# A change to a kernel

A Trainium2 kernel in Tile for eight cores. Each change is traced through the code before it is run; then its result is given, and at the end why.

## The inputs

From the reference program:

~~~python
kernel_name = 'mk_decoder_postln_d1_seqx_r4_0f1b91'
~~~

The reference program's inputs, by name, type and shape, before any split over the cores:

~~~text
x: bfloat16 [16, 256, 512]
ctx_2048: bfloat16 [16, 256, 512]
L0_attn_Wq: bfloat16 [512, 2048]
L0_attn_bq: bfloat16 [2048]
L0_attn_Wk: bfloat16 [512, 512]
L0_attn_bk: bfloat16 [512]
L0_attn_Wv: bfloat16 [512, 512]
L0_attn_bv: bfloat16 [512]
L0_attn_Wo: bfloat16 [2048, 512]
L0_attn_bo: bfloat16 [512]
L0_xattn_w: bfloat16 [512]
L0_xattn_u: bfloat16 [512]
L0_ffn_W: bfloat16 [512, 512]
L0_ffn_bias: bfloat16 [512]
L0_ffn_rw1: bfloat16 [64, 512]
L0_ffn_rb1: bfloat16 [64]
L0_ffn_rw2: bfloat16 [32, 64]
L0_ffn_rb2: bfloat16 [32]
L0_ffn_A: bfloat16 [16, 16, 512]
L0_ffn_B: bfloat16 [16, 512, 16]
L0_ffn_gates: bfloat16 [16]
~~~

## The kernel

This version passes the check below.

~~~python
import numpy as np
import ml_dtypes
import concourse.bass as bass
from concourse import mybir
from concourse.kernels.custom_comms.mesh import tile_mesh_allgather_device
BF = mybir.dt.bfloat16
F = mybir.dt.float32
U32 = mybir.dt.uint32
A = mybir.ActivationFunctionType
OP = mybir.AluOpType
RG = [list(range(8))]
SH = ("core_a", "core_b", "hbm")
H, HKV, D, G = 16, 4, 128, 4
SCALE = 0.25
EPS = 1e-5
SAFE = 2.0 ** 60
def input_shard_spec():
    return {"x": (SH, None, None), "ctx_2048": (SH, None, None)}
def _consts():
    d = np.arange(128)
    eye = np.eye(128)
    rot = np.zeros((128, 128))
    rot[d[0::2], d[1::2]] = -1.0
    rot[d[1::2], d[0::2]] = 1.0
    theta = 1.0 / 10000.0 ** (np.arange(0, 128, 2, dtype=np.float64) / 128)
    ang = np.arange(256)[None, :] * np.repeat(theta, 2)[:, None]
    sgn = np.where(d % 2 == 0, -1.0, 1.0)[:, None]
    e0 = np.zeros((128, 128))
    e0[0, :] = 1.0
    iota = np.broadcast_to(np.repeat(np.arange(16), 16)[None, :], (128, 256))
    return np.concatenate([eye, rot.T, e0, np.cos(ang), np.sin(ang), sgn * np.sin(ang), iota],
                          axis=1).astype(ml_dtypes.bfloat16)
def kernel(tc, ins, outs):
    nc = tc.nc
    V, S, T, P, SY = nc.vector, nc.scalar, nc.tensor, nc.gpsimd, nc.sync
    with tc.sbuf_pool(name="cst", bufs=1) as cs, tc.sbuf_pool(name="wk", bufs=2) as wk, \
            tc.sbuf_pool(name="act", bufs=3) as ac, \
            tc.psum_pool(name="mm", bufs=3) as pm, tc.psum_pool(name="po", bufs=2) as po, \
            tc.psum_pool(name="tp", bufs=2) as tpp, tc.psum_pool(name="ch", bufs=1) as pch:
        S.preload_act_table_set("natural_log_exp_and_others")
        warm = cs.tile([128, 512], BF, name="warm")
        V.memset(warm[:], 0.0)
        csa = cs.tile([128, 384], BF, name="csa")
        csb = cs.tile([128, 1024], BF, name="csb")
        tabs = nc.inline_tensor(_consts(), name="tables")
        xT = cs.tile([128, 4, 512], BF, name="xT")
        SY.dma_start_transpose(out=xT[:], in_=ins["x"][:].flatten_outer_dims())
        wk_s = cs.tile([128, 4, 512], BF, tag="sA", name="wk_s")
        SY.dma_start(out=wk_s[:], in_=ins["L0_attn_Wk"][:].rearrange("(n p) c -> p n c", p=128))
        SY.dma_start(out=csa[:], in_=tabs[:, 0:384])
        vec = cs.tile([32, 128], BF, name="vec")
        P.memset(vec[:], 0.0)
        P.dma_start(out=vec[16:20, :], in_=ins["L0_attn_bk"][:].rearrange("(h d) -> h d", d=128))
        P.dma_start(out=vec[0:16, :], in_=ins["L0_attn_bq"][:].rearrange("(h d) -> h d", d=128))
        P.dma_start(out=vec[20:24, :], in_=ins["L0_xattn_w"][:].rearrange("(h d) -> h d", d=128))
        P.dma_start(out=vec[24:28, :], in_=ins["L0_xattn_u"][:].rearrange("(h d) -> h d", d=128))
        P.dma_start(out=vec[28:29, 0:64], in_=ins["L0_ffn_rb1"][:].unsqueeze(0))
        SY.dma_start(out=csb[:], in_=tabs[:, 384:1408])
        wv_s = cs.tile([128, 4, 512], BF, tag="sB", name="wv_s")
        SY.dma_start(out=wv_s[:], in_=ins["L0_attn_Wv"][:].rearrange("(n p) c -> p n c", p=128))
        rowb = cs.tile([128, 3, 512], BF, name="rowb")
        V.memset(rowb[:], 0.0)
        for i, n in enumerate(("L0_attn_bv", "L0_attn_bo", "L0_ffn_bias")):
            P.dma_start(out=rowb[0:1, i, :], in_=ins[n][:].unsqueeze(0))
        rw2 = cs.tile([32, 64], BF, name="rw2")
        P.dma_start(out=rw2[:], in_=ins["L0_ffn_rw2"][:])
        rg = cs.tile([128, 2, 16], BF, name="rg")
        P.dma_start(out=rg[64:65, 0, :], in_=ins["L0_ffn_rb2"][0:16].unsqueeze(0))
        P.dma_start(out=rg[64:65, 1, :], in_=ins["L0_ffn_gates"][:].unsqueeze(0))
        wq_s = cs.tile([128, 4, 4, 512], BF, tag="bA", name="wq_s")
        for g in range(4):
            SY.dma_start(out=wq_s[:, g], in_=ins["L0_attn_Wq"][:, g * 512:(g + 1) * 512].rearrange("(n p) c -> p n c", p=128))
        wo_s = cs.tile([128, 16, 512], BF, tag="bB", name="wo_s")
        xn = cs.tile([128, 4, 512], BF, name="xn")
        vT = cs.tile([128, 4, 512], BF, name="vT")
        wT = cs.tile([128, 4, 512], BF, name="wT")
        aT = cs.tile([128, 4, 256], BF, name="aT")
        r1T = cs.tile([128, 4, 64], BF, name="r1T")
        bsb = cs.tile([128, 16, 4, 16], BF, name="bsb")
        def wo_load(q):
            SY.dma_start(out=wo_s[:, q * 4:(q + 1) * 4, :], in_=ins["L0_attn_Wo"][q * 512:(q + 1) * 512, :].rearrange("(n p) c -> p n c", p=128))
        def late_loads(k):
            if k == 0:
                wo_load(1)
            elif k == 1:
                wo_load(2)
                wo_load(3)
            elif k == 2:
                SY.dma_start(out=xn[:], in_=ins["x"][:].flatten_outer_dims().rearrange("(n p) c -> p n c", p=128))
                SY.dma_start_transpose(out=vT[:], in_=ins["ctx_2048"][:].flatten_outer_dims())
            elif k == 3:
                SY.dma_start_transpose(out=wT[:], in_=ins["L0_ffn_W"][:])
                SY.dma_start_transpose(out=r1T[:], in_=ins["L0_ffn_rw1"][:])
            elif k == 4:
                SY.dma_start_transpose(out=aT[:], in_=ins["L0_ffn_A"][:].flatten_outer_dims())
                SY.dma_start(out=bsb[:], in_=ins["L0_ffn_B"][:].rearrange("e (p j) r -> p e j r", j=4))
        wo_load(0)
        eye, rotT, e0 = (csa[:, i * 128:(i + 1) * 128] for i in range(3))
        cosb, sinb, sgnb = (csb[:, 256 * i:256 * (i + 1)] for i in range(3))
        iota = csb[:, 768:1024]
        def rep(tab, n):
            return tab.unsqueeze(1).to_broadcast([128, n, 256])
        def mm(shape=(128, 512), dt=F):
            return pm.tile(list(shape), dt, tag="mm", name="mm")
        def ch(shape=(128, 512), dt=F):
            return pch.tile(list(shape), dt, tag="ch", name="ch")
        wp = mm()
        for i in range(10):
            T.matmul(wp[:], lhsT=warm[:, 0:128], rhs=warm[:], start=(i == 0), stop=(i == 9))
        epst = cs.tile([128, 1], F, name="epst")
        V.memset(epst[:], EPS)
        vp = tpp.tile([128, 32], BF, tag="tp", name="vp")
        T.transpose(vp[:], vec[:], eye[0:32, 0:32])
        vc = cs.tile([128, 32], F, name="vc")
        V.tensor_copy(out=vc[:], in_=vp[:])
        cn = cs.tile([128, 4], F, name="cn")
        V.tensor_tensor(out=cn[:], in0=vc[:, 20:24], in1=vc[:, 24:28], op=OP.add)
        V.tensor_scalar(out=cn[:], in0=cn[:], scalar1=-1.0, scalar2=None, op0=OP.mult)
        kr = cs.tile([128, 4, 512], BF, name="kr")
        kcs = {}
        def kproj(j):
            p = mm()
            for c in range(4):
                T.matmul(p[:], lhsT=wk_s[:, c, j * 128:(j + 1) * 128], rhs=xT[:, c, :], start=(c == 0), stop=(c == 3))
            kb = ac.tile([128, 2, 256], BF, tag="kb", name="kb", bufs=2)
            S.activation(out=kb[:], in_=p[:].rearrange("p (b t) -> p b t", b=2), func=A.Identity, bias=vc[:, 16 + j:17 + j])
            kc = ac.tile([128, 2, 256], BF, tag="kc", name="kc", bufs=3)
            ks = ac.tile([128, 2, 256], BF, tag="ks", name="ks", bufs=3)
            V.tensor_tensor(out=kc[:], in0=kb[:], in1=rep(cosb, 2), op=OP.mult)
            V.tensor_tensor(out=ks[:], in0=kb[:], in1=rep(sinb, 2), op=OP.mult)
            kcs[j] = kc, ks
        def krope(j):
            kc, ks = kcs[j]
            p1 = mm()
            T.matmul(p1[:], lhsT=eye, rhs=kc[:].rearrange("p b t -> p (b t)"), start=True, stop=False)
            T.matmul(p1[:], lhsT=rotT, rhs=ks[:].rearrange("p b t -> p (b t)"), start=False, stop=True)
            V.tensor_copy(out=kr[:, j, :], in_=p1[:])
        va = cs.tile([128, 4, 4, 130], BF, name="va")
        P.memset(va[:, :, :, 128:130], 1.0)
        def vproj(tt):
            p = mm()
            for c in range(4):
                T.matmul(p[:], lhsT=xT[:, c, tt * 128:(tt + 1) * 128], rhs=wv_s[:, c, :], start=(c == 0), stop=False)
            T.matmul(p[:], lhsT=e0, rhs=rowb[:, 0, :], start=False, stop=True)
            S.activation(out=va[:, tt, :, 0:128], in_=p[:].rearrange("p (j d) -> p j d", j=4), func=A.Copy)
        bp = cs.tile([128, 2, 128, 4], BF, name="bp")
        r2 = cs.tile([128, 16], BF, name="r2")
        hs = [cs.tile([128, 128], BF, name=f"hs{k}") for k in range(2)]
        def prep_ffn():
            for hf in range(2):
                tp = tpp.tile([128, 4, 128], BF, tag="tp", name="tpB")
                for o4 in range(4):
                    src = wk.tile([128, 128], BF, tag="bsrc", name="bsrc")
                    P.tensor_copy(out=src[:].rearrange("p (e r) -> p e r", r=16), in_=bsb[:, hf * 8:(hf + 1) * 8, o4, :])
                    T.transpose(tp[:, o4, :], src[:], eye)
                S.activation(out=bp[:, hf].rearrange("p a j -> p j a"), in_=tp[:], func=A.Copy)
            tp = tpp.tile([64, 32], BF, tag="tp", name="tpR")
            T.transpose(tp[:], rw2[:], eye[0:32, 0:32])
            P.memset(r2[64:128, :], 0.0)
            V.tensor_copy(out=r2[0:64, :], in_=tp[:, 0:16])
            V.tensor_tensor(out=r2[64:65, :], in0=rg[64:65, 0, :], in1=rg[64:65, 1, :], op=OP.add)
            for k in range(2):
                P.memset(hs[k][64:128, :], 0.0)
                P.memset(hs[k][64:65, :], 1.0)
        qr = [cs.tile([128, 4, 4, 256], BF, name=f"qr{b}") for b in range(2)]
        mark = {}
        def qproj(b, g):
            qb = ac.tile([128, 4, 256], BF, tag="qb", name="qb")
            qw = ac.tile([128, 4, 256], BF, tag="qw", name="qw")
            for jp in range(2):
                p = mm((128, 2, 256))
                for jj in range(2):
                    j = jp * 2 + jj
                    for c in range(4):
                        T.matmul(p[:, jj, :], lhsT=wq_s[:, g, c, j * 128:(j + 1) * 128], rhs=xT[:, c, b * 256:(b + 1) * 256],
                                 start=(c == 0), stop=(c == 3))
                    S.activation(out=qb[:, j, :], in_=p[:, jj, :], func=A.Identity, bias=vc[:, g * 4 + j:g * 4 + j + 1])
            SY.dma_start(out=qw[0:128:2], in_=qb[1:128:2])
            last = SY.dma_start(out=qw[1:128:2], in_=qb[0:128:2])
            with tc.issue_after(last.ins):
                late_loads(b * 4 + g)
            V.tensor_tensor(out=qr[b][:, g], in0=qb[:], in1=rep(cosb, 4), op=OP.mult)
            V.tensor_tensor(out=qw[:], in0=qw[:], in1=rep(sgnb, 4), op=OP.mult)
            mark[b, g] = V.tensor_tensor(out=qr[b][:, g], in0=qr[b][:, g], in1=qw[:], op=OP.add).ins
        on = [cs.tile([128, 4, 4, 128], BF, name=f"on{tt}") for tt in range(4)]
        rl = cs.tile([128, 2, 4, 2, 4], F, name="rl")
        def attn(b, g):
            P0 = ac.tile([128, 4, 256], BF, tag="P0", name="P0", bufs=2)
            P1 = ac.tile([128, 4, 128], BF, tag="P1", name="P1", bufs=2)
            q = qr[b][:, g]
            s0 = b * 256
            for jp in range(2):
                p = mm((128, 2, 256))
                for jj in range(2):
                    T.matmul(p[:, jj], lhsT=kr[:, jp * 2 + jj, s0:s0 + 128], rhs=q[:, jp * 2 + jj, :], start=True, stop=True)
                S.activation(out=P0[:, jp * 2:jp * 2 + 2, :], in_=p[:], func=A.Exp, scale=SCALE)
            P.affine_select(out=P0[:, :, 0:128], in_=P0[:, :, 0:128], pattern=[[0, 4], [1, 128]], compare_op=OP.is_ge, fill=0.0, base=0, channel_multiplier=-1)
            p = mm((128, 4, 128))
            for j in range(4):
                T.matmul(p[:, j], lhsT=kr[:, j, s0 + 128:s0 + 256], rhs=q[:, j, 128:256], start=True, stop=True)
            S.activation(out=P1[:], in_=p[:], func=A.Exp, scale=SCALE)
            P.affine_select(out=P1[:], in_=P1[:], pattern=[[0, 4], [1, 128]], compare_op=OP.is_ge, fill=0.0, base=0, channel_multiplier=-1)
            for th in range(2):
                for jp in range(2):
                    o = po.tile([128, 2, 256], F, tag="o", name="o")
                    for jj in range(2):
                        j = jp * 2 + jj
                        T.matmul(o[:, jj, 0:129], lhsT=P0[:, j, th * 128:(th + 1) * 128], rhs=va[:, b * 2, j, 0:129], start=True, stop=(th == 0))
                        if th == 1:
                            T.matmul(o[:, jj, 0:129], lhsT=P1[:, j, :], rhs=va[:, b * 2 + 1, j, 0:129], start=False, stop=True)
                    r = rl[:, b, g, th, jp * 2:jp * 2 + 2]
                    V.reciprocal(r, o[:, :, 128])
                    V.tensor_tensor(out=on[b * 2 + th][:, g, jp * 2:jp * 2 + 2, :], in0=o[:, :, 0:128],
                                    in1=r.unsqueeze(2).to_broadcast([128, 2, 128]), op=OP.mult)
        def slow_attn(b, g):
            q = qr[b][:, g]
            for th in range(2):
                tt, ns = b * 2 + th, th + 1
                ss = ac.tile([128, 4, 256], F, tag="ss", name="ss", bufs=1)
                for st in range(ns):
                    p = mm((128, 4, 128))
                    for j in range(4):
                        s0 = b * 256 + st * 128
                        T.matmul(p[:, j], lhsT=q[:, j, th * 128:(th + 1) * 128], rhs=kr[:, j, s0:s0 + 128], start=True, stop=True)
                    S.activation(out=ss[:, :, st * 128:(st + 1) * 128], in_=p[:], func=A.Copy, scale=SCALE)
                diag = ss[:, :, th * 128:(th + 1) * 128]
                P.affine_select(out=diag, in_=diag, pattern=[[0, 4], [-1, 128]], compare_op=OP.is_ge, fill=-1e30, base=0, channel_multiplier=1)
                mx = ac.tile([128, 4], F, tag="mx", name="mx", bufs=1)
                V.tensor_reduce(out=mx[:], in_=ss[:, :, 0:ns * 128], axis=mybir.AxisListType.X, op=OP.max)
                V.tensor_tensor(out=ss[:, :, 0:ns * 128], in0=ss[:, :, 0:ns * 128],
                                in1=mx[:].unsqueeze(2).to_broadcast([128, 4, ns * 128]), op=OP.subtract)
                pn = ac.tile([128, 4, 256], BF, tag="P0", name="pn", bufs=2)
                S.activation(out=pn[:, :, 0:ns * 128], in_=ss[:, :, 0:ns * 128], func=A.Exp)
                pt = ac.tile([128, 2, 4, 128], BF, tag="qb", name="pt")
                for st in range(ns):
                    tp = tpp.tile([128, 4, 128], BF, tag="tp", name="tps")
                    for j in range(4):
                        T.transpose(tp[:, j, :], pn[:, j, st * 128:(st + 1) * 128], eye)
                    V.tensor_copy(out=pt[:, st], in_=tp[:])
                for jp in range(2):
                    o = po.tile([128, 2, 256], F, tag="o", name="os")
                    for jj in range(2):
                        j = jp * 2 + jj
                        for st in range(ns):
                            T.matmul(o[:, jj, 0:129], lhsT=pt[:, st, j, :], rhs=va[:, b * 2 + st, j, 0:129], start=(st == 0), stop=(st == ns - 1))
                    r = ac.tile([128, 2], F, tag="rs", name="rs", bufs=1)
                    V.reciprocal(r[:], o[:, :, 128])
                    V.tensor_tensor(out=on[tt][:, g, jp * 2:jp * 2 + 2, :], in0=o[:, :, 0:128],
                                    in1=r[:].unsqueeze(2).to_broadcast([128, 2, 128]), op=OP.mult)
        def softmax_flag():
            flat = rl[:].rearrange("p a b c d -> p (a b c d)")
            ex = wk.tile([128, 2], F, tag="ex", name="ex")
            V.tensor_reduce(out=ex[:, 0:1], in_=flat, axis=mybir.AxisListType.X, op=OP.max)
            V.tensor_reduce(out=ex[:, 1:2], in_=flat, axis=mybir.AxisListType.X, op=OP.min)
            bad = wk.tile([128, 2], BF, tag="bad", name="bad")
            V.tensor_scalar(out=bad[:, 0:1], in0=ex[:, 0:1], scalar1=SAFE, scalar2=None, op0=OP.is_gt)
            V.tensor_scalar(out=bad[:, 1:2], in0=ex[:, 1:2], scalar1=1.0 / SAFE, scalar2=None, op0=OP.is_lt)
            pf = ch((1, 2))
            T.matmul(pf[:], lhsT=va[:, 0, 0, 128:129], rhs=bad[:], start=True, stop=True)
            fl = wk.tile([1, 1], F, tag="fl", name="fl")
            V.tensor_reduce(out=fl[:], in_=pf[:], axis=mybir.AxisListType.X, op=OP.add)
            fi = wk.tile([1, 1], mybir.dt.int32, tag="flag", name="flag")
            V.tensor_copy(out=fi[:], in_=fl[:])
            return nc.values_load(fi[0:1, 0:1], min_val=0, max_val=256)
        def ln(ps, out, fast=False):
            st = wk.tile([128, 6], F, tag="st", name="st")
            mv = wk.tile([128, 2], F, tag="mv", name="mv")
            V.bn_stats(out=st[:], in_=ps)
            V.bn_aggr(out=mv[:], in_=st[:])
            lv = wk.tile([128, 1], F, tag="lv", name="lv")
            S.activation(out=lv[:], in_=mv[:, 1:2], func=A.Ln, bias=epst[:])
            rs = wk.tile([128, 1], F, tag="rs", name="rs")
            S.activation(out=rs[:], in_=lv[:], func=A.Exp, scale=-0.5)
            if fast:
                V.tensor_scalar(out=out, in0=ps, scalar1=mv[:, 0:1], scalar2=rs[:], op0=OP.subtract, op1=OP.mult)
            else:
                nm = wk.tile([128, 1], F, tag="nm", name="nm")
                V.scalar_tensor_tensor(out=nm[:], in0=mv[:, 0:1], scalar=-1.0, in1=rs[:], op0=OP.mult, op1=OP.mult)
                S.activation(out=out, in_=ps, func=A.Identity, scale=rs[:], bias=nm[:])
        x1a = cs.tile([128, 4, 512], BF, tag="sA", name="x1a")
        x1 = [x1a[:, tt, :] for tt in range(4)]
        x1Ta = cs.tile([128, 4, 4, 128], BF, name="x1Ta")
        x1T = [x1Ta[:, tt] for tt in range(4)]
        def attn_out(tt):
            oT = wk.tile([128, 16, 128], BF, tag="oT", name="oT")
            p = mm()
            T.matmul(p[:], lhsT=eye, rhs=xn[:, tt, :], start=True, stop=False)
            T.matmul(p[:], lhsT=e0, rhs=rowb[:, 1, :], start=False, stop=False)
            for q in range(2):
                tp = tpp.tile([128, 8, 128], BF, tag="tp", name="tpo")
                for i in range(8):
                    h = q * 8 + i
                    T.transpose(tp[:, i, :], on[tt][:, h // 4, h % 4, :], eye)
                if q == 0 and tt == 3:
                    V.tensor_copy(out=oT[:, 0:8, :], in_=tp[:])
                else:
                    S.activation(out=oT[:, q * 8:q * 8 + 8, :], in_=tp[:], func=A.Copy)
            for h in range(16):
                T.matmul(p[:], lhsT=oT[:, h, :], rhs=wo_s[:, h, :], start=False, stop=(h == 15))
            ln(p[:], x1[tt][:], fast=(tt == 3))
            tp = tpp.tile([128, 4, 128], BF, tag="tp", name="tpx")
            for c in range(4):
                T.transpose(tp[:, c, :], x1[tt][:, c * 128:(c + 1) * 128], eye)
            if tt < 2:
                S.activation(out=x1T[tt][:], in_=tp[:], func=A.Copy)
            else:
                V.tensor_copy(out=x1T[tt][:], in_=tp[:])
        prev = {}
        x2a = cs.tile([128, 4, 512], BF, tag="sB", name="x2a")
        x2 = [x2a[:, tt, :] for tt in range(4)]
        x2T = [cs.tile([128, 4, 128], BF, name=f"x2T_{tt}") for tt in range(4)]
        def wkv(tt):
            b, th = tt // 2, tt % 2
            o_ = wk.tile([128, 4, 129], F, tag="ob", name="ob")
            p_ = wk.tile([128, 4, 129], BF, tag="pb", name="pb")
            q_ = wk.tile([128, 4, 129], BF, tag="qbs", name="qbs")
            a2 = wk.tile([128, 4, 129], F, tag="a2", name="a2")
            e2 = wk.tile([128, 4, 129], BF, tag="e2", name="e2")
            ev = wk.tile([128, 4, 129], BF, tag="ev", name="ev")
            P.memset(a2[:, :, 0:1], 0.0)
            for t_, init, pv in zip((o_, ev, e2), (-1e38, 0.0, 0.0), prev.get(b, (None,) * 3)):
                if th == 0:
                    P.memset(t_[:, :, 0:1], init)
                else:
                    P.tensor_copy(out=t_[:, :, 0:1], in_=pv[:, :, 128:129])
            prev[b] = (o_, p_, q_)
            k = x1T[tt]
            v = vT[:, :, tt * 128:(tt + 1) * 128]
            dl = wk.tile([128, 4, 128], F, tag="dl", name="dl")
            gg = wk.tile([128, 4, 128], F, tag="gg", name="gg")
            ff = wk.tile([128, 4, 128], BF, tag="ff", name="ff")
            t1 = wk.tile([128, 4, 128], BF, tag="t1", name="t1")
            t2 = wk.tile([128, 4, 128], BF, tag="t2", name="t2")
            lt = wk.tile([128, 4, 128], F, tag="lt", name="lt")
            rc = wk.tile([128, 4, 128], BF, tag="rc", name="rc")
            y = wk.tile([128, 4, 128], BF, tag="y", name="y")
            nh = 2
            VP = P if tt < 2 else V
            w_ = 4 // nh
            for hh in range(nh):
                cc = slice(hh * w_, (hh + 1) * w_)
                for c in range(hh * w_, (hh + 1) * w_):
                    V.tensor_tensor_scan(out=o_[:, c, 1:129], data0=k[:, c, :], data1=vc[:, 20 + c:21 + c].to_broadcast([128, 128]),
                                         initial=o_[:, c, 0:1], op0=OP.max, op1=OP.add)
                VP.tensor_tensor(out=dl[:, cc], in0=k[:, cc], in1=o_[:, cc, 0:128], op=OP.subtract)
                S.activation(out=a2[:, cc, 1:129], in_=dl[:, cc], func=A.Exp, scale=-1.0)
                VP.tensor_scalar(out=gg[:, cc], in0=dl[:, cc], scalar1=0.0, scalar2=None, op0=OP.min)
                S.activation(out=e2[:, cc, 1:129], in_=gg[:, cc], func=A.Exp)
                for c in range(hh * w_, (hh + 1) * w_):
                    S.activation(out=ff[:, c, :], in_=dl[:, c, :], func=A.Exp, scale=-1.0, bias=cn[:, c:c + 1])
            for hh in range(nh):
                cc = slice(hh * w_, (hh + 1) * w_)
                def flat(t_):
                    return t_[:, cc].rearrange("p c t -> p (c t)")
                V.tensor_scalar(out=a2[:, cc, 1:129], in0=a2[:, cc, 1:129], scalar1=1.0, scalar2=None, op0=OP.min)
                V.tensor_tensor_scan(out=flat(q_), data0=flat(a2), data1=flat(e2), initial=0.0, op0=OP.mult, op1=OP.add)
                VP.tensor_scalar(out=ff[:, cc], in0=ff[:, cc], scalar1=1e13, scalar2=None, op0=OP.min)
                V.tensor_tensor(out=t2[:, cc], in0=ff[:, cc], in1=q_[:, cc, 0:128], op=OP.mult)
                S.activation(out=lt[:, cc], in_=t2[:, cc], func=A.Ln, bias=1.0)
                S.activation(out=rc[:, cc], in_=lt[:, cc], func=A.Exp, scale=-1.0)
                VP.tensor_tensor(out=ev[:, cc, 1:129], in0=e2[:, cc, 1:129], in1=v[:, cc], op=OP.mult)
                V.tensor_tensor_scan(out=flat(p_), data0=flat(a2), data1=flat(ev), initial=0.0, op0=OP.mult, op1=OP.add)
                V.tensor_tensor(out=t1[:, cc], in0=ff[:, cc], in1=p_[:, cc, 0:128], op=OP.mult)
                VP.tensor_tensor(out=t1[:, cc], in0=t1[:, cc], in1=v[:, cc], op=OP.add)
            for hh in range(nh):
                cc = slice(hh * w_, (hh + 1) * w_)
                V.tensor_tensor(out=y[:, cc], in0=t1[:, cc], in1=rc[:, cc], op=OP.mult)
            p = ch() if tt < 2 else mm()
            T.matmul(p[:], lhsT=eye, rhs=x1[tt][:], start=True, stop=False)
            for c in range(4):
                T.matmul(p[:, c * 128:(c + 1) * 128], lhsT=y[:, c, :], rhs=eye, start=False, stop=(c == 3))
            ln(p[:], x2[tt][:], fast=(tt == 3))
            tp = tpp.tile([128, 4, 128], BF, tag="tp", name="tpy")
            for c in range(4):
                T.transpose(tp[:, c, :], x2[tt][:, c * 128:(c + 1) * 128], eye)
            if tt < 3:
                S.activation(out=x2T[tt][:], in_=tp[:], func=A.Copy)
            else:
                V.tensor_copy(out=x2T[tt][:], in_=tp[:])
        o_dram = outs[0][:].rearrange("(r b) (h q) c -> b h q r c", b=2, h=2)
        evs = [None]
        def ffn(tt):
            xk = x2T[tt]
            mc = ch if tt < 2 else mm
            ph = mc((64, 128))
            for c in range(4):
                T.matmul(ph[:], lhsT=r1T[:, c, :], rhs=xk[:, c, :], start=(c == 0), stop=(c == 3))
            hb = wk.tile([64, 128], F, tag="hb", name="hb")
            hm = wk.tile([64, 128], F, tag="hm", name="hm")
            V.tensor_scalar(out=hm[:], in0=ph[:], scalar1=vc[0:64, 28:29], scalar2=-40.0, op0=OP.add, op1=OP.max)
            V.tensor_scalar(out=hb[:], in0=ph[:], scalar1=vc[0:64, 28:29], scalar2=None, op0=OP.add)
            S.activation(out=hm[:], in_=hm[:], func=A.Exp, scale=-1.0)
            S.activation(out=hm[:], in_=hm[:], func=A.Ln, bias=1.0)
            S.activation(out=hm[:], in_=hm[:], func=A.Exp, scale=-1.0)
            hv = hs[tt % 2]
            V.tensor_tensor(out=hv[0:64, :], in0=hb[:], in1=hm[:], op=OP.mult)
            pl = mc((128, 16))
            T.matmul(pl[:], lhsT=hv[:], rhs=r2[:], start=True, stop=True)
            m8 = wk.tile([128, 8], F, tag="m8", name="m8")
            i8 = wk.tile([128, 8], U32, tag="i8", name="i8")
            V.max(out=m8[:], in_=pl[:])
            sw = wk.tile([128, 4], F, tag="sw", name="sw")
            S.activation(out=sw[:, 2:3], in_=m8[:, 0:1], func=A.Exp, scale=-1.0, bias=m8[:, 1:2])
            S.activation(out=sw[:, 3:4], in_=sw[:, 2:3], func=A.Ln, bias=1.0)
            S.activation(out=sw[:, 0:1], in_=sw[:, 3:4], func=A.Exp, scale=-1.0)
            V.max_index(out=i8[:], in_max=m8[:], in_values=pl[:])
            fi = wk.tile([128, 2], F, tag="fi", name="fi")
            V.tensor_copy(out=fi[:], in_=i8[:, 0:2])
            V.tensor_tensor(out=sw[:, 1:2], in0=sw[:, 0:1], in1=sw[:, 2:3], op=OP.mult)
            def base():
                pb_ = mc()
                for c in range(4):
                    T.matmul(pb_[:], lhsT=xk[:, c, :], rhs=wT[:, c, :], start=(c == 0), stop=False)
                T.matmul(pb_[:], lhsT=eye, rhs=x2[tt][:], start=False, stop=False)
                T.matmul(pb_[:], lhsT=e0, rhs=rowb[:, 2, :], start=False, stop=False)
                return pb_
            if tt > 1:
                pb_ = base()
            pa = mc((128, 2, 128))
            for hf in range(2):
                for c in range(4):
                    T.matmul(pa[:, hf, :], lhsT=aT[:, c, hf * 128:(hf + 1) * 128], rhs=xk[:, c, :], start=(c == 0), stop=(c == 3))
            xa = wk.tile([128, 2, 128], BF, tag="xa", name="xa")
            S.activation(out=xa[:], in_=pa[:], func=A.Copy)
            c0 = wk.tile([128, 256], BF, tag="c0", name="c0")
            c1 = wk.tile([128, 256], BF, tag="c1", name="c1")
            V.tensor_scalar(out=c0[:], in0=iota, scalar1=fi[:, 0:1], scalar2=sw[:, 0:1], op0=OP.is_equal, op1=OP.mult)
            V.tensor_scalar(out=c1[:], in0=iota, scalar1=fi[:, 1:2], scalar2=sw[:, 1:2], op0=OP.is_equal, op1=OP.mult)
            pc = mc((128, 2, 128))
            for hf in range(2):
                T.matmul(pc[:, hf, :], lhsT=c0[:, hf * 128:(hf + 1) * 128], rhs=eye, start=True, stop=False)
                T.matmul(pc[:, hf, :], lhsT=c1[:, hf * 128:(hf + 1) * 128], rhs=eye, start=False, stop=True)
            wx = wk.tile([128, 2, 128], BF, tag="wx", name="wx")
            V.tensor_tensor(out=wx[:], in0=xa[:], in1=pc[:], op=OP.mult)
            if tt < 2:
                pb_ = base()
            for hf in range(2):
                T.matmul(pb_[:], lhsT=wx[:, hf, :], rhs=bp[:, hf].rearrange("p a j -> p (a j)"), start=False, stop=(hf == 1))
            ln(pb_[:], mines[tt][:], fast=(tt == 3))
        mines = [cs.tile([128, 512], BF, name=f"mine{tt}") for tt in range(4)]
        def send(tt):
            mine = mines[tt]
            if tt % 2 == 0:
                evs[0] = cs.tile([128, 2, 8, 512], BF, tag="bA" if tt == 0 else "bB", name=f"every{tt}")
            every = evs[0][:, tt % 2]
            tile_mesh_allgather_device(tc, every, mine[:], "R p f -> S p R f", replica_groups=RG)
            SY.dma_start(out=o_dram[tt // 2, tt % 2], in_=every)
        for j in range(4):
            kproj(j)
            if j >= 2:
                krope(j - 2)
        for tt in range(2):
            vproj(tt)
            krope(tt + 2)
        qproj(0, 0)
        vproj(2)
        vproj(3)
        qproj(0, 1)
        qproj(0, 2)
        attn(0, 0)
        qproj(0, 3)
        attn(0, 1)
        qproj(1, 0)
        attn(0, 2)
        qproj(1, 1)
        attn(0, 3)
        attn_out(0)
        qproj(1, 2)
        attn_out(1)
        attn(1, 0)
        qproj(1, 3)
        attn(1, 1)
        wkv(0)
        attn(1, 2)
        with tc.issue_after(mark[1, 1]):
            prep_ffn()
        attn(1, 3)
        flag = softmax_flag()
        attn_out(2)
        wkv(1)
        with tc.If(flag > 0):
            for b in range(2):
                for g in range(4):
                    slow_attn(b, g)
            for tt in range(3):
                attn_out(tt)
            wkv(0)
            wkv(1)
        attn_out(3)
        wkv(2)
        ffn(0)
        send(0)
        wkv(3)
        ffn(1)
        send(1)
        ffn(2)
        send(2)
        ffn(3)
        send(3)
~~~

## The check

Each version is built for the chip and then run in the instruction-level simulator with its race detector on. The run must end, and the outputs must be finite and agree with the reference within bounds. A version can fail by a data race, a semaphore race, a deadlock, NaN or inf, wrong values, a read of memory that it has not written, or a refusal by the build. The simulator fills memory that was never written with NaN and refuses most reads of bytes that still belong to an earlier tile. Tile gives a tile its slot at its first write; tiles of one tag take their slots in the order in which the code first writes them, while other ready work may be reordered; a deadlock over slots is found when the kernel is built.

## Change 1, to the kernel above

~~~diff
--- before.py
+++ after.py
@@ -81,20 +81,24 @@
             SY.dma_start(out=wo_s[:, q * 4:(q + 1) * 4, :], in_=ins["L0_attn_Wo"][q * 512:(q + 1) * 512, :].rearrange("(n p) c -> p n c", p=128))
         def late_loads(k):
             if k == 0:
-                wo_load(1)
+                SY.dma_start(out=xn[:], in_=ins["x"][:].flatten_outer_dims().rearrange("(n p) c -> p n c", p=128))
             elif k == 1:
-                wo_load(2)
-                wo_load(3)
+                SY.dma_start_transpose(out=vT[:], in_=ins["ctx_2048"][:].flatten_outer_dims())
             elif k == 2:
-                SY.dma_start(out=xn[:], in_=ins["x"][:].flatten_outer_dims().rearrange("(n p) c -> p n c", p=128))
-                SY.dma_start_transpose(out=vT[:], in_=ins["ctx_2048"][:].flatten_outer_dims())
+                SY.dma_start_transpose(out=wT[:], in_=ins["L0_ffn_W"][:])
             elif k == 3:
-                SY.dma_start_transpose(out=wT[:], in_=ins["L0_ffn_W"][:])
                 SY.dma_start_transpose(out=r1T[:], in_=ins["L0_ffn_rw1"][:])
+                SY.dma_start_transpose(out=aT[:], in_=ins["L0_ffn_A"][:].flatten_outer_dims())
             elif k == 4:
-                SY.dma_start_transpose(out=aT[:], in_=ins["L0_ffn_A"][:].flatten_outer_dims())
                 SY.dma_start(out=bsb[:], in_=ins["L0_ffn_B"][:].rearrange("e (p j) r -> p e j r", j=4))
-        wo_load(0)
+        for q in range(4):
+            wo_load(q)
+        def ix(t, i):
+            if isinstance(i, int):
+                return t[:, i]
+            v = t[:, bass.ds(i, 1)]
+            names = " ".join("abcd"[:len(v.shape) - 2])
+            return v.rearrange(f"p o {names} -> p (o {names.split()[0]}) {' '.join(names.split()[1:])}")
         eye, rotT, e0 = (csa[:, i * 128:(i + 1) * 128] for i in range(3))
         cosb, sinb, sgnb = (csb[:, 256 * i:256 * (i + 1)] for i in range(3))
         iota = csb[:, 768:1024]
@@ -162,7 +166,7 @@
             for k in range(2):
                 P.memset(hs[k][64:128, :], 0.0)
                 P.memset(hs[k][64:65, :], 1.0)
-        qr = [cs.tile([128, 4, 4, 256], BF, name=f"qr{b}") for b in range(2)]
+        qr = cs.tile([128, 8, 4, 256], BF, name="qr")
         mark = {}
         def qproj(b, g):
             qb = ac.tile([128, 4, 256], BF, tag="qb", name="qb")
@@ -179,15 +183,15 @@
             last = SY.dma_start(out=qw[1:128:2], in_=qb[0:128:2])
             with tc.issue_after(last.ins):
                 late_loads(b * 4 + g)
-            V.tensor_tensor(out=qr[b][:, g], in0=qb[:], in1=rep(cosb, 4), op=OP.mult)
+            V.tensor_tensor(out=qr[:, b * 4 + g], in0=qb[:], in1=rep(cosb, 4), op=OP.mult)
             V.tensor_tensor(out=qw[:], in0=qw[:], in1=rep(sgnb, 4), op=OP.mult)
-            mark[b, g] = V.tensor_tensor(out=qr[b][:, g], in0=qr[b][:, g], in1=qw[:], op=OP.add).ins
-        on = [cs.tile([128, 4, 4, 128], BF, name=f"on{tt}") for tt in range(4)]
+            mark[b, g] = V.tensor_tensor(out=qr[:, b * 4 + g], in0=qr[:, b * 4 + g], in1=qw[:], op=OP.add).ins
+        on = cs.tile([128, 4, 16, 128], BF, name="on")
         rl = cs.tile([128, 2, 4, 2, 4], F, name="rl")
         def attn(b, g):
             P0 = ac.tile([128, 4, 256], BF, tag="P0", name="P0", bufs=2)
             P1 = ac.tile([128, 4, 128], BF, tag="P1", name="P1", bufs=2)
-            q = qr[b][:, g]
+            q = qr[:, b * 4 + g]
             s0 = b * 256
             for jp in range(2):
                 p = mm((128, 2, 256))
@@ -210,18 +214,18 @@
                             T.matmul(o[:, jj, 0:129], lhsT=P1[:, j, :], rhs=va[:, b * 2 + 1, j, 0:129], start=False, stop=True)
                     r = rl[:, b, g, th, jp * 2:jp * 2 + 2]
                     V.reciprocal(r, o[:, :, 128])
-                    V.tensor_tensor(out=on[b * 2 + th][:, g, jp * 2:jp * 2 + 2, :], in0=o[:, :, 0:128],
+                    V.tensor_tensor(out=on[:, b * 2 + th, g * 4 + jp * 2:g * 4 + jp * 2 + 2, :], in0=o[:, :, 0:128],
                                     in1=r.unsqueeze(2).to_broadcast([128, 2, 128]), op=OP.mult)
         def slow_attn(b, g):
-            q = qr[b][:, g]
+            q = ix(qr, b * 4 + g)
             for th in range(2):
-                tt, ns = b * 2 + th, th + 1
+                ns = th + 1
                 ss = ac.tile([128, 4, 256], F, tag="ss", name="ss", bufs=1)
                 for st in range(ns):
                     p = mm((128, 4, 128))
                     for j in range(4):
-                        s0 = b * 256 + st * 128
-                        T.matmul(p[:, j], lhsT=q[:, j, th * 128:(th + 1) * 128], rhs=kr[:, j, s0:s0 + 128], start=True, stop=True)
+                        T.matmul(p[:, j], lhsT=q[:, j, th * 128:(th + 1) * 128], rhs=kr[:, j, bass.ds(b * 256 + st * 128, 128)],
+                                 start=True, stop=True)
                     S.activation(out=ss[:, :, st * 128:(st + 1) * 128], in_=p[:], func=A.Copy, scale=SCALE)
                 diag = ss[:, :, th * 128:(th + 1) * 128]
                 P.affine_select(out=diag, in_=diag, pattern=[[0, 4], [-1, 128]], compare_op=OP.is_ge, fill=-1e30, base=0, channel_multiplier=1)
@@ -242,11 +246,12 @@
                     for jj in range(2):
                         j = jp * 2 + jj
                         for st in range(ns):
-                            T.matmul(o[:, jj, 0:129], lhsT=pt[:, st, j, :], rhs=va[:, b * 2 + st, j, 0:129], start=(st == 0), stop=(st == ns - 1))
+                            T.matmul(o[:, jj, 0:129], lhsT=pt[:, st, j, :], rhs=ix(va, b * 2 + st)[:, j, 0:129],
+                                     start=(st == 0), stop=(st == ns - 1))
                     r = ac.tile([128, 2], F, tag="rs", name="rs", bufs=1)
                     V.reciprocal(r[:], o[:, :, 128])
-                    V.tensor_tensor(out=on[tt][:, g, jp * 2:jp * 2 + 2, :], in0=o[:, :, 0:128],
-                                    in1=r[:].unsqueeze(2).to_broadcast([128, 2, 128]), op=OP.mult)
+                    V.tensor_tensor(out=on[:, bass.ds(b * 2 + th, 1), bass.ds(g * 4 + jp * 2, 2), :].rearrange("p o j d -> p (o j) d"),
+                                    in0=o[:, :, 0:128], in1=r[:].unsqueeze(2).to_broadcast([128, 2, 128]), op=OP.mult)
         def softmax_flag():
             flat = rl[:].rearrange("p a b c d -> p (a b c d)")
             ex = wk.tile([128, 2], F, tag="ex", name="ex")
@@ -278,33 +283,36 @@
                 V.scalar_tensor_tensor(out=nm[:], in0=mv[:, 0:1], scalar=-1.0, in1=rs[:], op0=OP.mult, op1=OP.mult)
                 S.activation(out=out, in_=ps, func=A.Identity, scale=rs[:], bias=nm[:])
         x1a = cs.tile([128, 4, 512], BF, tag="sA", name="x1a")
-        x1 = [x1a[:, tt, :] for tt in range(4)]
         x1Ta = cs.tile([128, 4, 4, 128], BF, name="x1Ta")
-        x1T = [x1Ta[:, tt] for tt in range(4)]
-        def attn_out(tt):
+        def attn_mm(tt, p=None, split=False):
             oT = wk.tile([128, 16, 128], BF, tag="oT", name="oT")
-            p = mm()
-            T.matmul(p[:], lhsT=eye, rhs=xn[:, tt, :], start=True, stop=False)
+            if p is None:
+                p = mm()
+            T.matmul(p[:], lhsT=eye, rhs=ix(xn, tt), start=True, stop=False)
             T.matmul(p[:], lhsT=e0, rhs=rowb[:, 1, :], start=False, stop=False)
             for q in range(2):
                 tp = tpp.tile([128, 8, 128], BF, tag="tp", name="tpo")
                 for i in range(8):
-                    h = q * 8 + i
-                    T.transpose(tp[:, i, :], on[tt][:, h // 4, h % 4, :], eye)
-                if q == 0 and tt == 3:
+                    T.transpose(tp[:, i, :], ix(on, tt)[:, q * 8 + i, :], eye)
+                if q == 0 and split:
                     V.tensor_copy(out=oT[:, 0:8, :], in_=tp[:])
                 else:
                     S.activation(out=oT[:, q * 8:q * 8 + 8, :], in_=tp[:], func=A.Copy)
             for h in range(16):
                 T.matmul(p[:], lhsT=oT[:, h, :], rhs=wo_s[:, h, :], start=False, stop=(h == 15))
-            ln(p[:], x1[tt][:], fast=(tt == 3))
+            return p
+        def attn_ln(tt, p):
+            x1 = ix(x1a, tt)
+            ln(p[:], x1, fast=isinstance(tt, int) and tt == 3)
             tp = tpp.tile([128, 4, 128], BF, tag="tp", name="tpx")
             for c in range(4):
-                T.transpose(tp[:, c, :], x1[tt][:, c * 128:(c + 1) * 128], eye)
-            if tt < 2:
-                S.activation(out=x1T[tt][:], in_=tp[:], func=A.Copy)
+                T.transpose(tp[:, c, :], x1[:, c * 128:(c + 1) * 128], eye)
+            if isinstance(tt, int) and tt < 2:
+                S.activation(out=ix(x1Ta, tt), in_=tp[:], func=A.Copy)
             else:
-                V.tensor_copy(out=x1T[tt][:], in_=tp[:])
+                V.tensor_copy(out=ix(x1Ta, tt), in_=tp[:])
+        def attn_out(tt):
+            attn_ln(tt, attn_mm(tt))
         prev = {}
         x2a = cs.tile([128, 4, 512], BF, tag="sB", name="x2a")
         x2 = [x2a[:, tt, :] for tt in range(4)]
@@ -324,7 +332,7 @@
                 else:
                     P.tensor_copy(out=t_[:, :, 0:1], in_=pv[:, :, 128:129])
             prev[b] = (o_, p_, q_)
-            k = x1T[tt]
+            k = x1Ta[:, tt]
             v = vT[:, :, tt * 128:(tt + 1) * 128]
             dl = wk.tile([128, 4, 128], F, tag="dl", name="dl")
             gg = wk.tile([128, 4, 128], F, tag="gg", name="gg")
@@ -366,7 +374,7 @@
                 cc = slice(hh * w_, (hh + 1) * w_)
                 V.tensor_tensor(out=y[:, cc], in0=t1[:, cc], in1=rc[:, cc], op=OP.mult)
             p = ch() if tt < 2 else mm()
-            T.matmul(p[:], lhsT=eye, rhs=x1[tt][:], start=True, stop=False)
+            T.matmul(p[:], lhsT=eye, rhs=x1a[:, tt], start=True, stop=False)
             for c in range(4):
                 T.matmul(p[:, c * 128:(c + 1) * 128], lhsT=y[:, c, :], rhs=eye, start=False, stop=(c == 3))
             ln(p[:], x2[tt][:], fast=(tt == 3))
@@ -476,17 +484,18 @@
             prep_ffn()
         attn(1, 3)
         flag = softmax_flag()
-        attn_out(2)
+        attn_ln(2, attn_mm(2))
         wkv(1)
+        p3 = attn_mm(3, split=True)
         with tc.If(flag > 0):
-            for b in range(2):
-                for g in range(4):
+            with tc.For_i(0, 2) as b:
+                with tc.For_i(0, 4) as g:
                     slow_attn(b, g)
-            for tt in range(3):
-                attn_out(tt)
+            with tc.For_i(0, 4) as t:
+                attn_ln(t, attn_mm(t, p3))
             wkv(0)
             wkv(1)
-        attn_out(3)
+        attn_ln(3, p3)
         wkv(2)
         ffn(0)
         send(0)
~~~

### Trace

1. Hunks in diff order.
 - Loads: the four `wo_load` calls now stand ahead of the compute. `xn`, `vT`, `wT`, `aT` move to earlier `late_loads` slots; `r1T` stays at k=3 and `bsb` at k=4. `ix` is added.
 - `qr`: two tiles [128,4,4,256] become one [128,8,4,256].
 - `on`: four tiles [128,4,4,128] become one [128,4,16,128]. `qproj` and `attn` are reindexed.
 - `slow_attn`: `qr`, `kr`, `va` and `on` are indexed by runtime values.
 - `attn_out` splits into `attn_mm` (PSUM tag "mm") and `attn_ln`; the lists `x1` and `x1T` go.
 - `wkv` reads `x1Ta[:, tt]` and `x1a[:, tt]`.
 - Driver: `p3 = attn_mm(3, split=True)` stands before the `If`; the branch uses `For_i` loops and writes `p3`; `attn_ln(3, p3)` follows.

2. Loads. Does any consumer come in program order before its load?
 - `xn` is loaded in `qproj(0, 0)` (k=0) and first read in `attn_out(0)`.
 - `vT` at k=1, first read in `wkv(0)`.
 - `wT` at k=2, `r1T` and `aT` at k=3, first read in `ffn(0)`.
 - `bsb` at k=4, read in `prep_ffn()`, which comes after `qproj(1, 3)`.
 - All four quarters of `wo_s` are issued at the top, q*4..q*4+4 for q=0..3, covering 0..16.
 Each writer precedes its reader, so Tile sees a true dependency. `wo_s` is the first owner of tag "bB"; the next, `every2`, is first written in `send(2)`, after the last reads of `wo_s`.

3. Transposing DMAs. The Trainium skill's DMA page warns that two transposing streams in flight corrupt each other, and that transposes must stay apart from remote writes. All five transposes are still issued by `SY`, so they are one stream. The all-gathers start at `send(0)`. Moving transposes earlier only widens that gap, and Tile serializes transposes against collectives.

4. Merged `qr`. Writer `qr[:, b * 4 + g]`: (0,0) gives 0, (0,3) gives 3, (1,0) gives 4, (1,3) gives 7. Reader `q = qr[:, b * 4 + g]` in `attn` uses the same number, with shape [128,4,256], so `q[:, jp * 2 + jj, :]` is as before. Bytes per partition: 8*4*256*2 = 16384, equal to two tiles of 8192. Could tracking on the larger tile close a cycle? Any extra edge runs forward in program order. `mark[1, 1]` is made before `prep_ffn`. No cycle appears.

5. Merged `on`. Writer `on[:, b * 2 + th, g * 4 + jp * 2:g * 4 + jp * 2 + 2, :]`: (0,0,th 0,jp 0) gives row 0, heads 0..1; (1,3,th 1,jp 1) gives row 3, heads 14..15. The reader uses head `q * 8 + i`, 0..15, and old `h // 4, h % 4` is the same order. Size is 4*16*128*2 = 16384 bytes, equal to four tiles of 4096. No space is added.

6. `ix` by shape. For an int, `t[:, i]`. For a runtime value:
 - `xn`: slice [128,1,512], length 3, names "a", pattern `p o a -> p (o a) ` gives [128,512].
 - `on`: [128,1,16,128], names "a b", `p o a b -> p (o a) b` gives [128,16,128]; then `[:, q * 8 + i, :]` is [128,128].
 - `qr`: [128,4,256]. `va`: [128,4,130], then `[:, j, 0:129]`. `x1Ta`: [128,4,128], matching `tp`. `x1a`: [128,512].
 Dim 0 remains the partition, so the SBUF page's rule that partitions come from dim 0 alone is met; the runtime part is a free-dimension offset. All these operands are in SBUF, and no PSUM operand has a runtime offset.

7. Runtime index ranges in `slow_attn`. `b` is 0..1, `g` 0..3. `b * 4 + g` reaches 7 of 8. `b * 256 + st * 128` reaches 384, plus 128 is 512, the end of `kr`. `b * 2 + st` reaches 3 of 4. The output `bass.ds(g * 4 + jp * 2, 2)` reaches 14..16. Its rearrange `p o j d -> p (o j) d` merges a dimension of one with a dimension of two, giving [128,2,128], equal to `o[:, :, 0:128]`. In bounds. How many registers these expressions need per engine is not shown by the printed lines.

8. PSUM slots with `p3` live across the branch. Question: can `slow_attn` starve on "mm"? Banks are mm 3, po 2, tp 2, ch 1, eight in all. `p3` keeps one "mm" slot from `attn_mm(3)` to `attn_ln(3, p3)`. Inside the branch "mm" is requested only in `slow_attn`, as `p = mm((128, 4, 128))`, each freed by the following `S.activation`. `attn_mm(t, p3)` takes none, because `if p is None` is false, and `wkv(0)`, `wkv(1)` use `ch()`. Slots come from a free pool, so two remain to serve one or two live tiles. No tile there needs `p3` to be released. This closes unless slots rotated strictly, which the free-pool allocation contradicts.

9. Other slots in loop bodies. `ss`, `mx`, `rs` have one buffer, with th=0 and th=1 in order; each first tile's readers precede the second tile's write. `pn` uses "P0" with 2, `pt` uses "qb" with 3. In the `t` loop one `oT` (2 slots) and three "tp" tiles in sequence (2 slots) are needed; `tpx` waits for the copy of the first `tpo`, which depends on no later tile. No cycle.

10. Contents of `p3`. Branch not taken: `attn_mm(3)` leaves residual plus bias plus projection of row 3, and `attn_ln(3, p3)` reads it. Branch taken: t=0 starts with `start=True`, overwriting the bank; `attn_ln(0)` normalizes it. t=1, t=2 likewise, and t=3 recomputes row 3 from corrected `on`. After the loop `p3` holds row 3, which `attn_ln(3, p3)` reads. Both paths agree. `attn_ln(t=3)` also writes row 3 of `x1a`; the later call rewrites it with the same content.
 Is the next trip's matmul ordered after `bn_stats` and the normalizing read? They are program-ordered accesses of one tile, and the loop back edge drains all engines. No bank conflict with another tile: `p3` shares its bank with no live tile.

11. Does an accumulation group in `p3` get its bits cleared? `start=True` appears only on the first matmul of each group, and the transposes in `attn_mm` write "tp" banks. The bits of `p3` survive through `stop=(h == 15)`.

12. Branch flags in the split functions. `fast=isinstance(tt, int) and tt == 3` is false for a loop value, so the `nm` form is used: same arithmetic. `split` is True only for the pre-branch call, as `q == 0 and tt == 3` was. `attn_out(0)` and `attn_out(1)` remain valid calls. Row 2 uses `attn_ln(2, attn_mm(2))`, and its copy goes to `V`, as `tt < 2` is false.

13. Renamed reads. `k = x1Ta[:, tt]` has shape [128,4,128]; `rhs=x1a[:, tt]` is [128,512]. In the branch `wkv(0)` and `wkv(1)` follow the `t` loop, so rows 0 and 1 are rewritten before them; `wkv(2)` comes after, using row 2. `prev[0]` ends at the branch's tile but is not read after `wkv(1)`, so no tile written only in the branch escapes to the common path. `x1a` takes tag "sA" after the `wk_s` reads in `kproj`.

14. Weighing. No ordering, bounds, slot or value fault was found. The riskiest access is `p3`, written before the branch, conditionally in a loop, and read after it; the final trip t=3 closes its value, and `if p is None` closes its slot. The residual risk is the builder's handling of nested runtime loops in a branch and their registers, on which the printed lines are silent. The forecast is a pass.

Verdict before the run: it passes the check (chance of passing: 77 in 100).

### Result

The version deadlocked.

~~~text
concourse.bass_interp.DeadlockException: Deadlock detected!
Tile mm_1322 (needed by I-1297, BassTileLoopBlock from kernel.py::491) is waiting for a slot of tag 'mm' (without tag= or offset=, a tile's tag is its name) of pool 'mm' (bufs=3); only 1 of that tag's slots is held (by mm_1257), but this control-flow block can't start until as many are free as its body uses.
If the tiles on a line above must be live at the same time, raise bufs= for their tag or give some of them another tag.
Core 0 deadlocked waiting for tile slot mm_1322 (space=PSUM, bytes=262144, tag=Some("mm_mm_104")) in instruction I-1297
Core 0, ins I-1405, BassTileLoopBlock from kernel.py::494 deadlocked waiting for instruction I-1396, InstTensorTensor from kernel.py::253 to complete in instruction I-1405
Core 0, ins I-1405, BassTileLoopBlock from kernel.py::494 deadlocked waiting for instruction I-1404, InstTensorTensor from kernel.py::253 to complete in instruction I-1405
Core 0, ins I-1405, BassTileLoopBlock from kernel.py::494 deadlocked waiting for instruction I-1314, BassTileBranchHintPlaceholder from kernel.py::492 to start in instruction I-1405
Core 0, ins I-1405, BassTileLoopBlock from kernel.py::494 deadlocked waiting for instruction I-1311, BassTileBranchHintPlaceholder from kernel.py::492 to start in instruction I-1405
Core 0, ins I-1405, BassTileLoopBlock from kernel.py::494 deadlocked waiting for instruction I-1300, BassTileBranchHintPlaceholder from kernel.py::491 to start in instruction I-1405
Core 0, ins I-1405, BassTileLoopBlock from kernel.py::494 deadlocked waiting for instruction I-1302, BassTileBranchHintPlaceholder from kernel.py::491 to start in instruction I-1405
Core 0, ins I-1405, BassTileLoopBlock from kernel.py::494 deadlocked waiting for instruction I-1313, BassTileBranc
~~~

## Trying a fix

The message says that the loop block I-1297 cannot start: tag "mm" has three slots, only mm_1257 holds one, yet as many must be free as the body uses. The tile still live there is p3, taken by the new line `p3 = attn_mm(3, split=True)` and read after the `If`. Inside the loops `slow_attn` takes `p = mm((128, 4, 128))` once for th=0 and twice for th=1: three tiles against two free slots. Step 8 counted live tiles instead of the block's reservation. The lines on I-1405 likely follow from this; the last is cut. A repair must keep "mm" out of the loops while p3 lives. Tag "ch" cannot hold p3, since `wkv(0)` in the branch needs its only slot. Tag "o" has two slots that nothing holds there, so the scores go there.

~~~diff
--- before.py
+++ after.py
@@ -223,5 +223,5 @@
                 ss = ac.tile([128, 4, 256], F, tag="ss", name="ss", bufs=1)
                 for st in range(ns):
-                    p = mm((128, 4, 128))
+                    p = po.tile([128, 4, 128], F, tag="o", name="sc")
                     for j in range(4):
                         T.matmul(p[:, j], lhsT=q[:, j, th * 128:(th + 1) * 128], rhs=kr[:, j, bass.ds(b * 256 + st * 128, 128)],
~~~

No tile of tag "mm" is then allocated inside the branch, so p3 can stay live across it. The score tile has 2048 bytes per partition, as the "o" tile has, and PSUM stays at eight banks. Scores and outputs share two slots, each freed by a copy or a normalization that needs no later tile. The body takes more "o" tiles than slots, as it already did. Runtime offsets and registers, which the deadlock hid, remain the main risk. Chance of passing: 80 in 100.

The patched version passed the check.

The run confirms that the loops start while `p3` holds its slot; the patched version was not run on a chip. The patch cures the fault and keeps the whole change; scores and outputs now share two "o" slots. "A repair must keep "mm" out of the loops" is too strong: two "mm" slots were free, so a body that uses at most two such tiles would fit.

## Why change 1 failed

The rule comes from the message: a control-flow block "can't start until as many are free as its body uses". The patched body takes seven "o" tiles from two slots and passed, so a block asks for no more slots than its tag has. Before the change no "mm" tile lived across the `If`: `attn_out(2)` ended before it and `attn_out(3)` began after.

On a chip. The build stops while the instructions are being ordered, so no program exists and nothing reaches a chip.

The trace in hindsight. Step 8 asked the right question and named the right tile, then closed with "two remain to serve one or two live tiles". It assumed that a loop body takes slots one by one as they come free, but the change had just put that code in `For_i` blocks, and a block is admitted as a unit. The other half of that closing, that no strict rotation applies, answered a different hazard.

Step 9 repeated the liveness count for "tp" and the "ac" tags. Its conclusion holds, because the patched version leaves those tiles alone and passed, but the reasoning was the same.

Step 14 reported no slot fault and said that `if p is None` closes the slot of `p3`, but that line only keeps `attn_mm(t, p3)` from taking another slot. It did name the builder's handling of runtime loops in a branch as the residual risk, but tied it to no slot count.

To carry over. When a tile is kept live across a runtime loop or branch whose body does not use it, count every tile of its tag that the block's body allocates, not only those live at once, cap the count at the tag's `bufs`, and compare it with `bufs` minus the slots held outside.
